# A change to a kernel

A Trainium2 kernel in Tile for eight cores. Each change is traced through the code before it is run; then its result is given, and at the end why.

## The inputs

From the reference program:

~~~python
kernel_name = 'mk_macaron_d1_jaxref_r8_b66e17'
~~~

The reference program's inputs, by name, type and shape, before any split over the cores:

~~~text
L0_attn_x: bfloat16 [4, 512, 128]
L0_attn_ln1_g: bfloat16 [128]
L0_attn_ln1_b: bfloat16 [128]
L0_attn_wq: bfloat16 [128, 128]
L0_attn_wk: bfloat16 [128, 128]
L0_attn_wv: bfloat16 [128, 128]
L0_attn_wo: bfloat16 [128, 128]
L0_attn_ln2_g: bfloat16 [128]
L0_attn_ln2_b: bfloat16 [128]
L0_attn_w1: bfloat16 [128, 512]
L0_attn_w2: bfloat16 [512, 128]
L0_ffn_router_W: bfloat16 [128, 8]
L0_ffn_router_b: bfloat16 [8]
L0_ffn_W1: bfloat16 [8, 128, 512]
L0_ffn_b1: bfloat16 [8, 512]
L0_ffn_W2: bfloat16 [8, 512, 128]
L0_ffn_b2: bfloat16 [8, 128]
~~~

## The kernel

This version passes the check below. Parts that the changes do not touch are left out, as marked.

~~~python
from concourse import mybir, bass
from concourse.libnrt import PhysicalAddress, logical_to_physical_core_id, get_dma_mask_from_physical
BF = mybir.dt.bfloat16
F32 = mybir.dt.float32
U32 = mybir.dt.uint32
I8 = mybir.dt.int8
ALU = mybir.AluOpType
ACT = mybir.ActivationFunctionType
AX = mybir.AxisListType
POOL = mybir.EngineType.Pool
D, E, FF, H, T = 128, 8, 512, 16, 128
EPS = 1e-5
EPS2 = EPS * EPS / (1.0 + EPS)
PIECES = [(0, 256), (256, 128), (384, 128)]
STT = ["f00", "f01", "a0", "a1", "b0", "b1", "f10", "f11"]
EPS6 = 9.98377799987793e-07
LN2 = 0.6931471805599453
PE = mybir.EngineType.PE
TURNED = (1,)
MODE = "AADADADD"
FOURS, LATE = [[0, 1, 2, 3], [4, 5, 6, 7]], [[0, 1, 2, 3], [4, 5], [6], [7]]
GROUPS = {"00": FOURS, "01": LATE, "10": FOURS, "11": LATE}
DSET = [e for e in range(8) if MODE[e] == "D"]
def input_shard_spec():
    return {"L0_attn_x": ("core_a", ("core_b", "hbm"), None)}
def _phys(arm, rank):
    lg = arm.logical - arm.logical % 8 + rank
    return logical_to_physical_core_id(lg, arm.node_id_4, trn_type="TRN2")
def _transfer(src, dst, core, mask, sem):
    pa = PhysicalAddress.from_phys(core)
    return bass.RemoteDMATransfer(
        dma_engine_mask=mask, srcs=[src],
        dsts=[bass.Dst(dst, rid=pa.rid, pnc=pa.pnc, write_sem=sem.sem)])
def send_group(cc, arm, src, dst, ranks, sem, per):
    ps = _phys(arm, arm.logical % 8)
    taken, out = 0, []
    for r in ranks:
        pd = _phys(arm, r)
        free = get_dma_mask_from_physical(ps, pd) & ~taken
        mine = [e for e in range(16) if free >> e & 1][:per]
        assert len(mine) == per
        m = sum(1 << e for e in mine)
        taken |= m
        out.append(_transfer(src, dst, pd, m, sem))
    cc.remote_dma_fused(out)
def send_home(cc, arm, src, own, at, sem):
    r = arm.logical % 8
    ps, pd = _phys(arm, r), _phys(arm, 0)
    if r == 0:
        cc.remote_dma_fused([_transfer(src[k], at(0, k), ps, m, sem) for k, m in enumerate((0x00FF, 0xFF00))])
        return
    legal = [e for e in range(16) if get_dma_mask_from_physical(ps, pd) >> e & 1]
    home = [sum(1 << legal[(4 * r + 2 * k + i) % len(legal)] for i in (0, 1)) for k in range(2)]
    cc.remote_dma_fused([_transfer(src[k], at(r, k), pd, home[k], sem) for k in range(2)] +
                        [_transfer(src[0], own(0), ps, 0xFFFF & ~sum(home), sem)])
    for i in range(1, 3):
        cc.remote_dma_fused([_transfer(src[0], own(i), ps, 0xFFFF, sem)])
PE_NS = 0.52
def pe(n, cols):
    return n * max(cols * PE_NS, 26)
def dve(n, src="p", acc=1.0):
    return ((62 if src == "p" else 66) + n / acc) / 0.96
def act(n, src="p", ptr=0):
    return ((61 if src == "p" else 112) + n) / 1.2 + 93 * ptr
LAT = {("D", "D"): 127, ("D", "P"): 175, ("D", "G"): 155, ("D", "A"): 150,
# ... lines 66 to 69 left out
    def __init__(self, alts, deps, alloc, uses, bonus):
        self.alts, self.deps, self.alloc, self.uses, self.bonus = alts, deps, alloc, uses, bonus
        self.outs, self.extra, self.after, self.shared = [], 0, 0, False
        self.eng = self.fn = self.start = self.end = None
class Sched:
    CAP = {"z": 5, "s": 5, "y": 4, "m": 2, "a": 4}
    LONG, LONG_CAP = "yma", 7
    def __init__(self, n):
        self.free = [(0.0, b) for b in range(n)]
        self.held = dict.fromkeys(self.CAP, 0)
        self.ops, self.made, self.bonus, self.names = [], {}, 0, {}
        self.bank_of, self.users, self.cls, self.last = {}, {}, {}, {}
    def at(self, token, ns):
        self.made[token] = ns
    def alias(self, token, *others):
        all_ = []
        for t in (token, *others):
            m = self.made.get(t, [])
            all_ += m if isinstance(m, list) else [m]
        self.made[token] = all_
    def op(self, alts, rd=(), wr=(), alloc=None, cls=None, uses=(), extra=0):
        deps = []
        for t in rd:
            m = self.made[t]
            deps += m if isinstance(m, list) else [m]
        o = Op(alts, [d for d in deps if isinstance(d, Op)], alloc, list(uses), self.bonus)
        o.after = max([d for d in deps if not isinstance(d, Op)], default=0)
        o.extra = extra
        for d in o.deps:
            d.outs.append(o)
        for t in wr:
            self.made[t] = o
        if alloc:
            self.cls[alloc] = cls
            o.uses.append(alloc)
        for u in o.uses:
            self.users.setdefault(u, []).append(o)
        n = self.names[wr[0]] = self.names.get(wr[0], 0) + 1
        o.name = wr[0] + "'" * (n - 1)
        self.ops.append(o)
        return o
    def ranks(self):
        for o in reversed(self.ops):
            own = min(a[1] for a in o.alts) + o.extra
            o.path = own + max([d.path + 160 for d in o.outs], default=0)
            o.bonus = max([o.bonus] + [d.bonus for d in o.outs if not d.shared])
            o.base = -(o.path + o.bonus)
    def run(self, order="", hold=False):
# ... lines 118 to 130 left out
        def ready(o, e):
            r = o.after
            for d in o.deps:
                if d.end is None:
                    return None
                r = max(r, d.end + d.extra + LAT[d.eng, e])
# ... lines 137 to 140 left out
            if o.alloc:
                c = self.cls[o.alloc]
                if not self.free or self.held[c] >= self.CAP[c] or (
                        c in self.LONG and sum(self.held[k] for k in self.LONG) >= self.LONG_CAP):
                    return None
                r = max(r, min(self.free)[0])
                if len(self.free) == 1 and any(w.rank < o.rank and all(d.end is not None for d in w.deps)
                                               for w in wants):
                    return None
            return r
        while left:
            nxt = []
            for e in "PDAG":
                if clock[e] > t + 1e-6:
                    nxt.append(clock[e])
                    continue
                best, soon = None, []
                for o in left:
                    mine = [a for a in o.alts if a[0] == e]
                    if not mine:
                        continue
                    r = ready(o, e)
                    if r is None:
                        continue
                    if r > t + 1e-6:
                        nxt.append(r)
                        if len(o.alts) == 1:
                            soon.append((r, o.rank))
                        continue
                    if len(o.alts) > 1 and any(
                            a[0] != e and max(clock[a[0]], ready(o, a[0])) + a[1] < t + mine[0][1] - 1 for a in o.alts):
                        nxt.append(t + 20)
                        continue
                    if best is None or o.rank < best[0].rank:
                        best = (o, mine[0])
                if best and not (hold and any(w < best[0].rank and r < t + 0.6 * best[1][1] for r, w in soon)):
                    o, a = best
                    o.eng, o.fn, o.start, o.end = e, a[2], t, t + a[1]
                    clock[e] = o.end
                    left.remove(o)
                    nxt.append(o.end)
                    if o.alloc:
                        b = min(self.free)
# ... lines 184 to 187 left out
                    for u in o.uses:
                        self.last[u] = (e, o.end)
                        if all(x.end is not None for x in self.users[u]):
                            self.held[self.cls[u]] -= 1
                            self.free.append((max(x.end for x in self.users[u]) + 150, self.bank_of[u]))
            later = [n for n in nxt if n > t + 1e-6]
            if left:
# ... lines 195 to 198 left out
    def keep_warm(self, fn, first, gap=330, ns=270):
        held = []
        for name, b in self.bank_of.items():
            us = self.users[name]
            held.append((b, min(u.start for u in us) - 50, max(u.end for u in us) + 150))
        pes = [o for o in self.ops if o.eng == "P"]
        new, t = [], first
        for o in pes + [None]:
            if o is None:
                break
            while t > 0 and o.start - t >= gap:
                ok = [b for b in range(8) if not any(h[0] == b and h[1] < t + ns and h[2] > t for h in held)]
                if ok:
                    d = Op([], [], None, [], 0)
                    d.eng, d.start, d.end, d.fn = "P", t, t + ns, (lambda b=ok[-1]: fn(b))
                    new.append(d)
                t += ns
            t = max(t, o.end)
        self.ops = sorted(self.ops + new, key=lambda o: o.start)
        return self.ops
def kernel(tc, ins, outs):
    nc = tc.nc
    x, out = ins["L0_attn_x"], outs[0]
    I = {k[3:]: v for k, v in ins.items()}
    V, A, G, P = nc.vector, nc.scalar, nc.gpsimd, nc.tensor
# ... lines 224 to 226 left out
    ):
        banks = [pp.tile([128, 512], F32, name=f"bank{i}") for i in range(8)]
        S = Sched(8)
        def sb(name, shape, dt=F32):
            return cp.tile(shape, dt, name=name)
        def bank(name, dt=F32):
            b = banks[S.bank_of[name]][:]
            return b if dt == F32 else b.bitcast(dt)
# ... lines 235 to 239 left out
        rb = sb("rb", [T, E], BF)
        b2n = sb("b2n", [128, D], BF)
        V.memset(b1n[:].bitcast(F32), 0.0)
        V.memset(b2n[:].bitcast(F32), 0.0)
        wqkv = sb("wqkv", [D, 3, D], BF)
        lnp = sb("lnp", [4, D], BF)
# ... lines 246 to 261 left out
        for k in range(0, E, 2):
            nc.sync.dma_start(out=w1[:, k:k + 2, :], in_=w1d[:, k:k + 2, :])
            if k == 0:
                A.dma_start(out=rb[:], in_=I["ffn_router_b"][None, :].broadcast_to([T, E]))
                A.dma_start(out=b2n[:E], in_=I["ffn_b2"][:, :])
            nc.sync.dma_start(out=w2[:, k:k + 2], in_=w2d[:, k:k + 2])
        for i, n in enumerate(("wk", "wv", "wq")):
# ... lines 269 to 279 left out
        for k in range(4):
            S.at(f"w1{k}", 3500 + 1600 * k)
            S.at(f"w2{k}", 4300 + 1600 * k)
        for n, ns in (("b1n", 3600), ("rw", 2600), ("rb", 4300), ("b2n", 5100), ("wqkv", 9700), ("lnp", 10300),
                      ("wo", 11200), ("aw1", 11800), ("aw2", 12200), ("w1r", 16500), ("rwp", 18000), ("rw0", 18000)):
            S.at(n, ns)
# ... lines 286 to 317 left out
        x0 = [sb(f"x0{t}", [T, 1]) for t in range(2)]
        pick = [sb(f"pick{t}", [T, D]) for t in range(2)]
        x3 = [sb(f"x3{t}", [T, D]) for t in range(2)]
        ve = [sb(f"ve{t}", [T, D + H], BF) for t in range(2)]
        with tc.manual_schedule():
# ... lines 323 to 340 left out
            for _ in range(7):
                P.matmul(banks[7][:], lhsT=junk[:, 0:128], rhs=junk[:], start=True, stop=True)
        seen = {}
        def passes(key, total, ap, pairs):
            for l, r in pairs:
                n = seen[key] = seen.get(key, 0) + 1
                P.matmul(ap, lhsT=l, rhs=r, start=n == 1, stop=n == total)
        def pe_op(n, cols, fn, **k):
            return S.op([("P", pe(n, cols), fn)], **k)
        def ve_op(ns, fn, **k):
            return S.op([("D", ns, fn)], **k)
        def copy_op(o, name, n, dt=F32, p=128, scale=None, **k):
            src = lambda: bank(name, dt)[:p, :n]
            return S.op([("D", dve(n, acc=2 if dt == BF else 1), lambda: V.tensor_copy(out=o, in_=src())),
                         ("A", act(n), lambda: A.copy(o, src()))], uses=[name], **k)
        def stats(key, src, tok, uses=()):
            st, mv = stt[:, STT.index(key), :], sb("mv" + key, [T, 2])
            ve_op(202, lambda: V.bn_stats(out=st[:, :6], in_=src()), rd=[tok] + (["mvf00"] if key == "f01" else []), wr=["st" + key], uses=uses)
            ve_op(75, lambda: V.bn_aggr(out=mv[:], in_=st), rd=["st" + key], wr=["mv" + key])
            return mv
        def rstd(key, mv, mvtok, more=None):
            r = sb("rs" + key, [T, 1])
            c = mv[:, 1:2]
            if more:
                c = sb("rc" + key, [T, 1])[:]
                ve_op(69, lambda: V.tensor_scalar(out=c, in0=mv[:, 1:2], scalar1=more, scalar2=None, op0=ALU.add),
                      rd=[mvtok], wr=["rc" + key])
            S.op([("G", 505, lambda: G.tensor_tensor(out=r[:], in0=c, in1=nhalf[:], op=ALU.pow))],
                 rd=["rc" + key if more else mvtok], wr=["rs" + key])
            return r
        def norm(key, src, tok, mv, mvtok, r, rtok, dt, pool=False, uses=(), o=None):
            c = 1 if o else 0
            o = o or sb("nrm" + key, [T, D], dt)
            f = lambda eng: lambda: eng.tensor_scalar(out=o[:, c:], in0=src()[:, c:], scalar1=mv[:, 0:1], scalar2=r[:],
                                                      op0=ALU.subtract, op1=ALU.mult)
            alts = [("D", 318 if dt == F32 or c else 223, f(V))] + ([("G", 763, f(G))] if pool else [])
            S.op(alts, rd=[tok, mvtok, rtok], wr=["nrm" + key], uses=uses)
            return o
        def transposed(key, src, tok):
            pe_op(1, 128, lambda: P.transpose(out=bank("T" + key, BF)[:, :128], in_=src[:], identity=ident[:]),
                  rd=[tok], wr=["T" + key], alloc="T" + key, cls="s")
        def gains(i, later):
            S.op([("D", 163, lambda: V.tensor_scalar(out=gc[i][:], in0=cen[:], scalar1=lnT[:, 2 * i:2 * i + 1],
                                                     scalar2=10.0 if i else (1.0 + EPS) ** -0.5,
                                                     op0=ALU.mult, op1=ALU.mult))], rd=["cen", "lnT0"] + later, wr=[f"gc{i}"])
            S.op([("G", 250, lambda: G.tensor_copy(out=bb[i][:], in_=lnT[:, 2 * i + 1:2 * i + 2].broadcast_to([128, 128])))],
                 rd=["lnT0"] + later, wr=[f"bb{i}"])
        def mlp_weights():
            gains(1, ["kvs0"])
            pe_op(1, 512, lambda: P.matmul(bank("aw1g")[:], lhsT=gc[1][:], rhs=aw1[:], start=True, stop=True),
                  rd=["gc1", "aw1"], wr=["aw1gP"], alloc="aw1g", cls="s")
            copy_op(aw1g[:], "aw1g", 512, rd=["aw1gP"], wr=["aw1g"])
            pe_op(1, 512, lambda: P.matmul(bank("bu")[:], lhsT=bb[1][:], rhs=aw1[:], start=True, stop=True),
                  rd=["bb1", "aw1"], wr=["buP"], alloc="bu", cls="s")
            S.op([("D", dve(512), lambda: V.tensor_scalar(out=bu10[:], in0=bank("bu"), scalar1=10.0, scalar2=None, op0=ALU.mult)),
                  ("A", act(512), lambda: A.activation(bu10[:], bank("bu"), ACT.Copy, scale=10.0))],
                 rd=["buP"], wr=["bu10"], uses=["bu"])
        def consts():
            S.bonus = 0
            def b1_t():
                for c in range(4):
                    P.transpose(out=bank("b1t", BF)[:, c * E:(c + 1) * E], in_=b1n[:E, c::4], identity=ident[:E, :E])
            pe_op(4, 32, b1_t, rd=["b1n"], wr=["b1tp"], alloc="b1t", cls="s")
            ve_op(98, lambda: V.tensor_copy(out=b1t[:].rearrange("p e c -> p c e"),
                                            in_=bank("b1t", BF)[:, :32].rearrange("p (c e) -> p c e", e=E)),
                  rd=["b1tp"], wr=["b1t"], uses=["b1t"])
            ve_op(85, lambda: V.tensor_scalar(out=nb1[:], in0=b1t[:], scalar1=-1.0, scalar2=None, op0=ALU.mult),
                  rd=["b1t"], wr=["nb1"])
            def late_ones():
                for tile_, v in ((oneb[:], 1.0), (one[:, 0, :], 1.0 / 128), (one[:, 1, :], 0.0), (one[:, 2, :], 1.0 / 128),
                                 (eps_row[:], 0.0),
                                 (eps_row[0:1], EPS6), (eps_row[32:33], 1e-6 - EPS6)):
                    G.memset(tile_, v)
            S.op([("G", 900, late_ones)], rd=["rsf01"], wr=["ones"])
            S.op([("G", 80, lambda: G.iota(iota8[:], pattern=[[1, E]], base=0, channel_multiplier=0))],
                 rd=["rsf01"], wr=["iota"])
            def head_mask():
                G.memset(hm[:], 1.0)
                G.affine_select(out=hm[:], in_=hm[:], compare_op=ALU.is_ge, fill=0.0,
                                base=0, pattern=[[-8, H]], channel_multiplier=1)
                G.affine_select(out=hm[:], in_=hm[:], compare_op=ALU.is_ge, fill=0.0,
                                base=7, pattern=[[8, H]], channel_multiplier=-1)
                for t in range(2):
                    G.memset(ve[t][:, D:], 1.0)
            S.op([("G", 750, head_mask)], rd=["rsf01"], wr=["hm"])
            S.op([("G", 260, lambda: G.tensor_copy(out=mask[:, 0:D].rearrange("p (h e) -> p h e", e=8),
                                                   in_=hm[:].unsqueeze(2).broadcast_to([128, H, 8])))], rd=["hm"], wr=["m0"])
            S.op([("G", 110, lambda: G.tensor_copy(out=mask[:, D:], in_=hm[:]))], rd=["m0"], wr=["mask"])
            pe_op(1, 128, lambda: P.transpose(out=bank("lnp", BF)[:, :4], in_=lnp[:], identity=ident[:4, :4]),
                  rd=["lnp"], wr=["lnpT"], alloc="lnp", cls="s")
            ve_op(69, lambda: V.tensor_copy(out=lnT[:], in_=bank("lnp", BF)[:, :4]), rd=["lnpT"], wr=["lnT0"], uses=["lnp"])
            S.op([("G", 250, lambda: G.tensor_copy(out=ident32[:], in_=ident[:]))], rd=["rsf01"], wr=["ident32"])
            S.op([("D", 102, lambda: V.tensor_scalar(out=cen[:], in0=ident[:], scalar1=-1.0 / D, scalar2=None,
                                                     op0=ALU.add))], rd=["nb1"], wr=["cen"])
            gains(0, [])
            flat = lambda t: t[:].rearrange("p a b -> p (a b)")
            def b_kvq():
                P.matmul(bank("bkvq")[:, :384], lhsT=oneb[:], rhs=flat(one), start=True, stop=False)
                P.matmul(bank("bkvq")[:, :384], lhsT=bb[0][:], rhs=flat(wqkv), start=False, stop=True)
            pe_op(1, 384, lambda: P.matmul(bank("wkvq")[:, :384], lhsT=gc[0][:], rhs=flat(wqkv), start=True, stop=True),
                  rd=["gc0", "wqkv"], wr=["wkvqP"], alloc="wkvq", cls="s")
            copy_op(flat(wkvq), "wkvq", 384, rd=["wkvqP"], wr=["wkvq"])
            pe_op(2, 384, b_kvq, rd=["bb0", "wqkv", "ones"], wr=["bkvqP"], alloc="bkvq", cls="s")
            copy_op(flat(bkvq), "bkvq", 384, rd=["bkvqP"], wr=["bkvq"])
        def ffn2_weights():
            for e in range(E):
                for f in range(2):
                    at = slice(f * 256, f * 256 + 256)
                    sub = lambda eng, e=e, at=at: eng.tensor_tensor(out=w1p[:, e, at], in0=w1[:, e, at], in1=w1r[:, e, at], op=ALU.subtract)
                    S.op([("D", 202, lambda sub=sub: sub(V)), ("G", 623, lambda sub=sub: sub(G))], rd=["w1r", f"w1{e // 2}"],
                         wr=[f"w1s{e}{f}"])
            for k in range(0, E, 2):
                S.op([("G", 10, lambda k=k: nc.sync.dma_start(out=w1p[0:1, k:k + 2], in_=I["ffn_b1"][k:k + 2].unsqueeze(0)))],
                     rd=[f"w1s{e}{f}" for e in range(k, k + 2) for f in range(2)], wr=[f"w1p{k}"], extra=2300)
        def ffn_in(t, src, tok, w, uses=()):
            q = f"{w}{t}"
            mv = stats("f" + q, src, tok, uses)
            r = rstd("f" + q, mv, "mvf" + q)
            xn = norm("f" + q, src, tok, mv, "mvf" + q, r, "rsf" + q, BF, uses=uses,
                      o=xn1[t] if w else None)
            if w:
                S.op([("D", 190, lambda: V.tensor_scalar(out=x0[t][:], in0=x3[t][:, 0:1], scalar1=mv[:, 0:1], scalar2=r[:],
                                                        op0=ALU.subtract, op1=ALU.mult)),
                      ("G", 339, lambda: G.tensor_scalar(out=x0[t][:], in0=x3[t][:, 0:1], scalar1=mv[:, 0:1], scalar2=r[:],
                                                         op0=ALU.subtract, op1=ALU.mult))],
                     rd=[f"x3s_{t}", "mvf" + q, "rsf" + q], wr=["x0" + q])
            if w:
                transposed("f" + q, xn, "nrmf" + q)
            else:
                pe_op(1, 128, lambda: P.matmul(bank("Tf" + q)[:, :128], lhsT=xn[:], rhs=perm[:], start=True, stop=True),
                      rd=["nrmf" + q], wr=["Tf" + q], alloc="Tf" + q, cls="s")
            xT = sb("xT" + q, [D, T], BF)
            copy_op(xT[:], "Tf" + q, 128, BF if w else F32, rd=["Tf" + q], wr=["xT" + q])
            return xT, xn
        def ffn(t, src, tok, w, otile, otok, xT, xn):
            q = f"{w}{t}"
            turned = w == 0 and t in TURNED
            lg, mx = sb("lg" + q, [T, E]), sb("mx" + q, [T, 8])
            ix, oh, ohf = sb("ix" + q, [T, 8], U32), ohs[q], sb("ohf" + q, [T, E])
            ex, sm, pr, nm = sb("ex" + q, [T, E]), sb("sm" + q, [T, 1]), sb("pr" + q, [T, 1]), sb("nm" + q, [T, 1])
            gT = sb("gT" + q, [128, T], BF)
            pe_op(1, 8, lambda: P.matmul(bank("lp" + q)[:, :E], lhsT=xT[:], rhs=(rwp if w else rw)[:], start=True, stop=True),
                  rd=["xT" + q, "rwp" if w else "rw"], wr=["lp" + q], alloc="lp" + q, cls="s")
            if w:
                ve_op(138, lambda: V.scalar_tensor_tensor(out=lg[:], in0=rw0[:], scalar=x0[t][:], in1=bank("lp" + q)[:, :E],
                                                         op0=ALU.mult, op1=ALU.add),
                      rd=["lp" + q, "rw0", "x0" + q], wr=["lg" + q], uses=["lp" + q])
            else:
                ve_op(77, lambda: V.tensor_tensor(out=lg[:], in0=bank("lp" + q)[:, :E], in1=rb[:], op=ALU.add),
                      rd=["lp" + q, "rb"], wr=["lg" + q], uses=["lp" + q])
            ve_op(77, lambda: V.max(out=mx[:], in_=lg[:]), rd=["lg" + q], wr=["mx" + q])
            ve_op(77, lambda: V.max_index(out=ix[:], in_max=mx[:], in_values=lg[:]), rd=["mx" + q, "lg" + q], wr=["ix" + q])
            if w:
                ohi = sb("ohi" + q, [T, E], U32)
                ve_op(77, lambda: V.tensor_tensor(out=ohi[:], in0=iota8[:], in1=ix[:, 0:1].broadcast_to([T, E]), op=ALU.is_equal),
                      rd=["ix" + q, "iota"], wr=["ohi" + q])
            else:
                ve_op(77, lambda: V.tensor_tensor(out=ohf[:], in0=iota8[:], in1=ix[:, 0:1].broadcast_to([T, E]), op=ALU.is_equal),
                      rd=["ix" + q, "iota"], wr=["ohf" + q])
            if w == 0:
                S.op([("G", 151, lambda: G.tensor_scalar(out=nm[:], in0=mx[:, 0:1], scalar1=-1.0, scalar2=LN2,
                                                         op0=ALU.mult, op1=ALU.add))], rd=["mx" + q], wr=["nm" + q])
                S.op([("A", 286, lambda: A.activation(ex[:], lg[:], ACT.Exp, bias=nm[:], accum_out=sm[:]))],
                     rd=["nm" + q, "lg" + q], wr=["sm" + q])
            else:
                dl = sb("dl" + q, [T, E])
                S.op([("G", 281, lambda: G.tensor_scalar(out=dl[:], in0=lg[:], scalar1=mx[:, 0:1], scalar2=LN2,
                                                         op0=ALU.subtract, op1=ALU.add))], rd=["mx" + q, "lg" + q], wr=["dl" + q])
                for i in (0, 4):
                    S.op([("G", 980, lambda i=i: G.tensor_tensor(out=ex[:, i:i + 4], in0=ee[:, i:i + 4],
                                                                 in1=dl[:, i:i + 4], op=ALU.pow))],
                         rd=["dl" + q] + (["ex" + q] if i else []), wr=["ex" + q])
                ve_op(75, lambda: V.reduce_sum(out=sm[:], in_=ex[:], axis=AX.X), rd=["ex" + q], wr=["sm" + q])
            ve_op(75, lambda: V.reciprocal(out=pr[:], in_=sm[:]), rd=["sm" + q], wr=["pr" + q])
            g, gtok, gb = (ohi, "ohi" + q, oh) if w else (ohf, "ohf" + q, oh)
            if w == 0:
                g, gb, gtok = sb("g" + q, [T, E]), gbs[t], "g" + q
                ve_op(133, lambda: V.tensor_scalar(out=g[:], in0=ohf[:], scalar1=pr[:], scalar2=None, op0=ALU.mult),
                      rd=["ohf" + q, "pr" + q], wr=["g" + q])
            S.op([("G", 150, lambda: G.tensor_copy(out=gb[:, :E], in_=g[:]))], rd=[gtok], wr=["gb" + q])
            pe_op(1, 128, lambda: P.transpose(out=bank("gp" + q, BF)[:, :T], in_=gb[:], identity=ident[:]),
                  rd=["gb" + q], wr=["gp" + q], alloc="gp" + q, cls="s")
            copy_op(gT[:], "gp" + q, T, BF, rd=["gp" + q], wr=["gT" + q])
            starts = []
            for group in GROUPS[q]:
                ytok = []
                Y = f"y{q}{group[0]}"
                for k, e in enumerate(group):
                    Z = f"z{q}{e}"
                    h = sb(f"h{q}{e}", [128, 4, T], BF)
                    def l1(Z=Z, e=e):
                        for c in range(4):
                            P.matmul(bank(Z)[:, c * T:(c + 1) * T], lhsT=(w1p if w else w1)[:, e, c::4], rhs=xT[:], start=True, stop=True)
                    pe_op(4, 128, l1, rd=["xT" + q] + ([f"w1s{e}0", f"w1s{e}1", f"w1p{e // 2 * 2}"] if w else [f"w1{e // 2}"]), wr=[Z], alloc=Z, cls="z")
                    parts = [f"h{Z}0"]
                    if w:
                        S.op([("D", dve(4 * T), lambda Z=Z, h=h: V.tensor_scalar(
                                  out=h[:].rearrange("p c t -> p (c t)"), in0=bank(Z), scalar1=0.0, scalar2=None, op0=ALU.max)),
                              ("A", act(4 * T), lambda Z=Z, h=h: A.activation(
                                  h[:].rearrange("p c t -> p (c t)"), bank(Z), ACT.Relu))],
                             rd=[Z], wr=[f"h{Z}0"], uses=[Z])
                    elif MODE[e] == "D":
                        ve_op(dve(4 * T), lambda Z=Z, h=h, e=e: V.tensor_tensor(
                            out=h[:], in0=bank(Z).rearrange("p (c t) -> p c t", t=T),
                            in1=nb1[:, e, :].unsqueeze(2).broadcast_to([128, 4, T]), op=ALU.max),
                            rd=[Z, "nb1"], wr=[f"h{Z}0"], uses=[Z])
                    else:
                        for c0 in (0, 2):
                            def relu(Z=Z, h=h, c0=c0, e=e):
                                for c in (c0, c0 + 1):
                                    A.activation(h[:, c, :], bank(Z)[:, c * T:(c + 1) * T], ACT.Relu, bias=b1t[:, e, c:c + 1])
                            S.op([("A", 2 * act(T, "p", 1), relu)], rd=[Z, "b1t"], wr=[f"h{Z}{c0}"], uses=[Z])
                        parts.append(f"h{Z}2")
                    ytok.append(f"Y{Z}")
                    def l2(h=h, e=e, k=k, Y=Y):
                        for c in range(4):
                            P.matmul(bank(Y)[:, k * D:(k + 1) * D], lhsT=h[:, c, :], rhs=w2[:, e, c, :],
                                     start=c == 0, stop=c == 3)
                    pe_op(4, 128, l2, rd=parts + [f"w2{e // 2}"] + ([ytok[0]] if k else []), wr=[f"Y{Z}"],
                          **(dict(alloc=Y, cls="y") if k == 0 else dict(uses=[Y])))
                if w:
                    for k, e in enumerate(group):
                        ve_op(198, lambda k=k, e=e, Y=Y: V.copy_predicated(
                            out=pick[t][:], mask=ohi[:, e:e + 1].broadcast_to([T, D]), data=bank(Y)[:, k * D:(k + 1) * D]),
                            rd=ytok + ["ohi" + q], wr=[f"pick{q}{e}"], uses=[Y])
                    continue
                for k in range(0, len(group), 2):
                    es = group[k:k + 2]
                    e0, n = es[0], len(es)
                    starts.append(e0)
                    yg = sb(f"yg{q}{e0}", [T, n, D], BF)
                    def gate_v(yg=yg, Y=Y, k=k, e0=e0, n=n):
                        V.tensor_tensor(out=yg[:], in0=bank(Y)[:, k * D:(k + n) * D].rearrange("p (k d) -> p k d", d=D),
                                        in1=g[:, e0:e0 + n].unsqueeze(2).broadcast_to([T, n, D]), op=ALU.mult)
                    def gate_a(yg=yg, Y=Y, k=k, e0=e0, n=n):
                        for i in range(n):
                            A.activation(yg[:, i, :], bank(Y)[:, (k + i) * D:(k + i + 1) * D], ACT.Copy, scale=g[:, e0 + i:e0 + i + 1])
                    S.op([("D", dve(n * D), gate_v), ("A", n * act(D, "p", 1), gate_a)], rd=ytok + [gtok],
                         wr=[f"yg{q}{e0}"], uses=[Y])
                    later = e0 != GROUPS[q][0][0]
                    pe_op(n, 128, lambda yg=yg, n=n: passes("acc" + q, 10, bank("acc" + q)[:, :D], [
                        (ident[:], yg[:, i, :]) for i in range(n)]), rd=[f"yg{q}{e0}"] + ([f"acc{q}0"] if later else []),
                        wr=[f"acc{q}{e0}"],
                        **(dict(uses=["acc" + q]) if later else dict(alloc="acc" + q, cls="a")))
                    if turned:
                        pe_op(n, 128, lambda yg=yg, n=n: passes("act" + q, 10, bank("act" + q)[:, :T], [
                            (yg[:, i, :], ident[:]) for i in range(n)]),
                            rd=[f"yg{q}{e0}"] + ([f"act{q}0"] if later else []), wr=[f"act{q}{e0}"],
                            **(dict(uses=["act" + q]) if later else dict(alloc="act" + q, cls="a")))
            if q == "00":
                for e in DSET:
                    def b1w2(e=e):
                        for c in range(4):
                            P.matmul(bank("bp")[:, e:e + 1], lhsT=w2[:, e, c, :], rhs=nb1[:, e, c:c + 1], start=c == 0, stop=c == 3)
                    pe_op(4, 1, b1w2, rd=["nb1", f"w2{e // 2}"] + (["bp%d" % DSET[0]] if e != DSET[0] else []), wr=[f"bp{e}"],
                          **(dict(alloc="bp", cls="s") if e == DSET[0] else dict(uses=["bp"])))
                e0 = DSET[0]
                while e0 in DSET:
                    e1 = next(e for e in range(e0, 9) if e not in DSET)
                    ve_op(73, lambda e0=e0, e1=e1: V.tensor_scalar(out=b2c[:, e0:e1], in0=bank("bp")[:, e0:e1], scalar1=-1.0,
                                                                   scalar2=None, op0=ALU.mult),
                          rd=[f"bp{e}" for e in DSET], wr=[f"b2c{e0}"], uses=["bp"])
                    e0 = next((e for e in DSET if e > e1), None)
                def b2_all():
                    P.matmul(bank("b2e")[:, :D], lhsT=ident[:], rhs=b2n[:], start=True, stop=False)
                    P.matmul(bank("b2e")[:, :D], lhsT=b2c[:], rhs=ident[:], start=False, stop=True)
                pe_op(2, 128, b2_all, rd=["b2n"] + [k for k in S.made if k.startswith("b2c")], wr=["b2eP"], alloc="b2e", cls="s")
                copy_op(b2e[:], "b2e", D, rd=["b2eP"], wr=["b2e"])
            if w:
                x3b = sb(f"x3b{t}", [T, D])
                pe_op(1, 128, lambda: P.matmul(bank("b2" + q)[:, :D], lhsT=gT[:], rhs=b2n[:], start=True, stop=True),
                      rd=["gT" + q, "b2n"], wr=["b2" + q], alloc="b2" + q, cls="s")
                ve_op(263, lambda: V.scalar_tensor_tensor(out=x3b[:], in0=bank("b2" + q)[:, :D], scalar=pr[:], in1=src,
                                                          op0=ALU.mult, op1=ALU.add), rd=["b2" + q, "pr" + q, tok], wr=["x3b" + q], uses=["b2" + q])
                ve_op(263, lambda: V.scalar_tensor_tensor(out=otile[:], in0=pick[t][:], scalar=pr[:], in1=x3b[:],
                                                          op0=ALU.mult, op1=ALU.add),
                      rd=["x3b" + q] + [f"pick{q}{e}" for e in range(E)], wr=[otok])
                return
            pe_op(1, 128, lambda: passes("acc" + q, 10, bank("acc" + q)[:, :D], [(gT[:], b2e[:])]),
                  rd=["gT" + q, "b2e", f"acc{q}0"], wr=[f"accb{q}"], uses=["acc" + q])
            if turned:
                pe_op(2, 128, lambda: passes("act" + q, 10, bank("act" + q)[:, :T], [(b2e[:], gT[:]), (xb[:, t, :], perm[:])]),
                      rd=["gT" + q, "b2e", f"act{q}0"], wr=[f"actb{q}"], uses=["act" + q])
                S.alias(f"actb{q}", *[f"act{q}{e}" for e in starts])
            pe_op(1, 128, lambda: passes("acc" + q, 10, bank("acc" + q)[:, :D], [(perm[:], xb[:, t, :])]),
                  rd=[f"acc{q}0"], wr=[otok], uses=["acc" + q])
            S.alias(otok, *[f"acc{q}{e}" for e in starts], f"accb{q}")
        def attention(t):
            q, X = f"{t}", f"acc0{t}"
            tok = f"x1_{t}"
            src = lambda: bank(X)[:, :D]
            x1T, x1 = sb("x1T" + q, [D, T], BF), sb("x1" + q, [T, D])
            mv = stats("a" + q, src, tok, [X])
            copy_op(x1[:], X, D, rd=[tok, "st" + "a" + q], wr=["x1s" + q])
            if t in TURNED:
                copy_op(x1T[:], f"act0{t}", T, rd=[f"actb0{t}"], wr=["x1T" + q])
            else:
                x1h = sb("x1h" + q, [T, D], BF)
                copy_op(x1h[:], X, D, rd=[tok], wr=["x1h" + q])
                transposed("a" + q, x1h, "x1h" + q)
                copy_op(x1T[:], "Ta" + q, 128, BF, rd=["Ta" + q], wr=["x1T" + q])
            r2 = rstd("a" + q, mv, "mva" + q)
            pe_op(1, 128, lambda: P.matmul(bank("k" + q)[:, :D], lhsT=x1T[:], rhs=wkvq[:, 0, :], start=True, stop=True),
                  rd=["x1T" + q, "wkvq"], wr=["kP" + q], alloc="k" + q, cls="z")
            pe_op(1, 256, lambda: P.matmul(bank("vq" + q)[:, :2 * D], lhsT=x1T[:],
                                           rhs=wkvq[:, 1:3, :].rearrange("p a b -> p (a b)"), start=True, stop=True),
                  rd=["x1T" + q, "wkvq"], wr=["vqP" + q], alloc="vq" + q, cls="z")
            def scaled(nm, o, src_bank, at, i):
                ve_op(263, lambda: V.scalar_tensor_tensor(out=o, in0=bank(src_bank)[:, at:at + D], scalar=r2[:],
                                                          in1=bkvq[:, i, :], op0=ALU.mult, op1=ALU.add),
                      rd=["kP" + q if i == 0 else "vqP" + q, "rsa" + q, "bkvq"], wr=[nm + q], uses=[src_bank])
            def phi(nm, k1):
                ex, o = sb(f"e{nm}{q}", [T, D]), sb(f"p{nm}{q}", [T, D], BF)
                S.op([("A", act(128, "s", 1), lambda: A.activation(ex[:], k1[:], ACT.Exp, bias=neg1[:]))],
                     rd=[nm + q], wr=[f"e{nm}{q}"])
                ve_op(202, lambda: V.scalar_tensor_tensor(out=o[:], in0=ex[:], scalar=1.0, in1=k1[:],
                                                          op0=ALU.min, op1=ALU.max),
                      rd=[f"e{nm}{q}", nm + q], wr=[f"p{nm}{q}"])
                return o
# ... lines 660 to 663 left out
            pk = phi("k", k1)
            pe_op(1, 144, lambda: P.matmul(bank("kvp" + q)[:, :D + H], lhsT=pk[:], rhs=ve[t][:], start=True, stop=True),
                  rd=["pk" + q, "ve" + q], wr=["kvp" + q], alloc="kvp" + q, cls="s")
            ve_op(219, lambda: V.tensor_tensor(out=kvs[t][:], in0=bank("kvp" + q)[:, :D + H], in1=mask[:], op=ALU.mult),
                  rd=["kvp" + q, "mask"], wr=["kvs" + q], uses=["kvp" + q])
            S.op([("G", 300, lambda: exchange(t))], rd=["kvs" + q], wr=["kvr" + q], extra=1700)
# ... lines 670 to 672 left out
            r1 = rstd("h" + q, mv, "mva" + q, EPS - EPS2)
            hf = norm("h" + q, lambda: x1[:], "x1s" + q, mv, "mva" + q, r1, "rsh" + q, F32, pool=True)
            x1hf = sb("x1hf" + q, [T, D])
            S.op([("G", 409, lambda: G.tensor_tensor(out=x1hf[:], in0=x1[:], in1=hf[:], op=ALU.add))],
                 rd=["x1s" + q, "nrmh" + q], wr=["x1hf" + q])
            if t == 1:
                S.op([("A", 1450, lambda: A.activation(tiny[:], tiny[:], ACT.Gelu_apprx_tanh))],
                     rd=["eq0", "eq1", "ek0", "ek1", "sm00", "sm01"], wr=["gelu"]).shared = True
            return hf, x1hf, pq
        def attention_out(t, hf, x1hf, pq, x3):
            q = f"{t}"
            pe_op(1, 50, lambda: P.matmul(bank("den" + q)[:, :H], lhsT=oneb[:], rhs=eps_row[:], start=True, stop=False),
                  rd=["pqT" + q, "ones"], wr=["nde" + q], alloc="den" + q, cls="a")
            def mm_den():
                for s in range(4):
                    P.matmul(bank("den" + q)[:, :H], lhsT=pq[:], rhs=kvr[t][:, s, D:], start=False, stop=s == 3)
            def mm_num():
                for s in range(4):
                    P.matmul(bank("num" + q)[:, :D], lhsT=pq[:], rhs=kvr[t][:, s, :D], start=s == 0, stop=s == 3)
            pe_op(4, 50, mm_den, rd=["kvr" + q, "pqT" + q, "nde" + q], wr=["den" + q], uses=["den" + q])
            pe_op(4, 128, mm_num, rd=["den" + q], wr=["num" + q], alloc="num" + q, cls="s")
            rd, at = sb("rd" + q, [T, H]), sb("at" + q, [T, D], BF)
            ve_op(165, lambda: V.reciprocal(out=rd[:], in_=bank("den" + q)[:, :H]), rd=["den" + q], wr=["rd" + q],
                  uses=["den" + q])
            ve_op(202, lambda: V.tensor_tensor(out=at[:].rearrange("p (h e) -> p h e", e=8),
                                               in0=bank("num" + q)[:, :D].rearrange("p (h e) -> p h e", e=8),
                                               in1=rd[:].unsqueeze(2).broadcast_to([T, H, 8]), op=ALU.mult),
                  rd=["rd" + q, "num" + q], wr=["at" + q], uses=["num" + q])
            transposed("o" + q, at, "at" + q)
# ... lines 702 to 707 left out
            M = "mo" + q
# ... lines 709 to 722 left out
            for h, (f0, n) in enumerate(PIECES):
                U, W = f"u{q}{h}", slice(f0, f0 + n)
                pe_op(1, n, lambda U=U, W=W, n=n: P.matmul(bank(U)[:, :n], lhsT=x2T[:], rhs=aw1g[:, W], start=True, stop=True),
                      rd=["x2T" + q, "aw1g"], wr=[U], alloc=U, cls="z")
                ve_op(65 + dve(n), lambda U=U, W=W, n=n: V.scalar_tensor_tensor(
                          out=qi[:, W], in0=bank(U)[:, :n], scalar=r[:], in1=bu10[:, W], op0=ALU.mult, op1=ALU.add),
                      rd=[U, "rsb" + q, "bu10"], wr=["qi" + U], uses=[U])
                S.op([("A", act(n, "s"), lambda W=W: A.activation(ga[:, W], qi[:, W], ACT.Gelu_apprx_tanh, scale=0.1))],
                     rd=["qi" + U, "gelu"], wr=["ga" + U])
                def t_ga(U=U, W=W, n=n):
                    for c in range(n // 128):
                        P.transpose(out=bank("G" + U, BF)[:, c * 128:(c + 1) * 128],
                                    in_=ga[:, W][:, c * 128:(c + 1) * 128], identity=ident[:])
                pe_op(n // 128, 128, t_ga, rd=["ga" + U], wr=["GT" + U], alloc="G" + U, cls="z")
                copy_op(gaT[:, f0 // 128:(f0 + n) // 128, :].rearrange("p c t -> p (c t)"), "G" + U, n, BF, rd=["GT" + U], wr=["gaT" + U])
                pe_op(n // 128, 128, lambda f0=f0, n=n: passes(M, 6, bank(M)[:, :D], [
                    (gaT[:, c, :], aw2[:, c, :]) for c in range(f0 // 128, (f0 + n) // 128)]), rd=["gaT" + U, "aw2", "mob" + q],
                    wr=["mo" + U], uses=[M])
            S.alias(f"x3_{t}", *[f"mou{q}{h}" for h in range(len(PIECES))])
            copy_op(x3[:], M, D, rd=[f"x3_{t}"], wr=[f"x3s_{t}"])
        with tc.collective(replica_groups=[list(range(8))],
                           shared_outs=[a[:] for a in (*kvr, *og)], sems=4) as cc:
            sems = cc.sems
            def exchange(t):
                for arm in tc.SwitchCoreId([POOL]):
                    r = arm.logical % 8
                    g = r // 4 * 4
                    send_group(cc, arm, kvs[t][:], kvr[t][:, r - g, :], range(g, g + 4), sems[t], 4)
                cc.wait_inc(sems[t], 16, acquire=[kvr[t][:]])
            def gather(t):
                def at(r, k):
                    return og[t][r % 2 * 64:r % 2 * 64 + 64, r // 2, k, :]
                for arm in tc.SwitchCoreId([POOL]):
                    send_home(cc, arm, [yo[t][64 * k:64 * k + 64, :] for k in range(2)], lambda i: at(i, 0), at, sems[2 + t])
                cc.wait_inc(sems[2 + t], 44, acquire=[og[t][:]])
                ov = out.rearrange("(g t) (j p s) d -> p g t j (s d)", g=2, t=2, j=2, s=2)
                for g, e in enumerate((nc.sync, A if t else nc.sync)):
                    e.dma_start(out=ov[:, g, t], in_=og[t][:, 2 * g:2 * g + 2].rearrange("p j s d -> p j (s d)"))
            got, xT = [], []
            for t in range(2):
                S.bonus = 40000 * (1 - t)
                xT.append(ffn_in(t, lambda t=t: xb[:, t, :], "x", 0))
            S.bonus = 0
            consts()
            for t in range(2):
                S.bonus = 40000 * (1 - t)
                ffn(t, None, "x", 0, None, f"x1_{t}", *xT[t])
                got.append(attention(t))
            S.bonus = 40000
            mlp_weights()
# ... lines 773 to 782 left out
            S.run()
            order = S.keep_warm(lambda b: P.matmul(banks[b][:], lhsT=junk[:, 0:128], rhs=junk[:], start=True, stop=True), 5000)
            with tc.manual_schedule():
                for o in order:
                    o.fn()
~~~

## The check

Each version is built for the chip and then run in the instruction-level simulator with its race detector on. The run must end, and the outputs must be finite and agree with the reference within bounds. A version can fail by a data race, a semaphore race, a deadlock, NaN or inf, wrong values, a read of memory that it has not written, or a refusal by the build. The simulator fills memory that was never written with NaN and refuses most reads of bytes that still belong to an earlier tile. Tile gives a tile its slot at its first write; tiles of one tag take their slots in the order in which the code first writes them, while other ready work may be reordered; a deadlock over slots is found when the kernel is built.

## Change 1, to the kernel above

~~~diff
--- before.py
+++ after.py
@@ -412,6 +412,9 @@
                                  (eps_row[0:1], EPS6), (eps_row[32:33], 1e-6 - EPS6)):
                     G.memset(tile_, v)
             S.op([("G", 900, late_ones)], rd=["rsf01"], wr=["ones"])
+            for t_ in range(2):
+                if GROUPS[f"1{t_}"] is LATE:
+                    S.op([("G", 200, lambda t_=t_: G.memset(pick[t_][:], 0.0))], rd=["rsf01"], wr=[f"pick{t_}"])
             S.op([("G", 80, lambda: G.iota(iota8[:], pattern=[[1, E]], base=0, channel_multiplier=0))],
                  rd=["rsf01"], wr=["iota"])
             def head_mask():
@@ -522,6 +525,17 @@
                   rd=["gb" + q], wr=["gp" + q], alloc="gp" + q, cls="s")
             copy_op(gT[:], "gp" + q, T, BF, rd=["gp" + q], wr=["gT" + q])
             starts = []
+            if w:
+                x3b = sb(f"x3b{t}", [T, D])
+                pe_op(1, 128, lambda: P.matmul(bank("b2" + q)[:, :D], lhsT=gT[:], rhs=b2n[:], start=True, stop=True),
+                      rd=["gT" + q, "b2n"], wr=["b2" + q], alloc="b2" + q, cls="s")
+                ve_op(263, lambda: V.scalar_tensor_tensor(out=x3b[:], in0=bank("b2" + q)[:, :D], scalar=pr[:], in1=src,
+                                                          op0=ALU.mult, op1=ALU.add), rd=["b2" + q, "pr" + q, tok], wr=["x3b" + q], uses=["b2" + q])
+                lone = [g_[0] for g_ in GROUPS[q] if len(g_) == 1]
+                if lone:
+                    gl = sb("gl" + q, [T, E])
+                    ve_op(73, lambda: V.tensor_scalar(out=gl[:], in0=ohi[:], scalar1=pr[:], scalar2=None, op0=ALU.mult),
+                          rd=["ohi" + q, "pr" + q], wr=["gl" + q])
             for group in GROUPS[q]:
                 ytok = []
                 Y = f"y{q}{group[0]}"
@@ -558,11 +572,26 @@
                                      start=c == 0, stop=c == 3)
                     pe_op(4, 128, l2, rd=parts + [f"w2{e // 2}"] + ([ytok[0]] if k else []), wr=[f"Y{Z}"],
                           **(dict(alloc=Y, cls="y") if k == 0 else dict(uses=[Y])))
+                if w and len(group) == 1:
+                    e = group[0]
+                    to, totok = (otile, otok) if group is GROUPS[q][-1] else (sb(f"x3c{q}{e}", [T, D]), f"x3c{q}{e}")
+                    fr, frtok = sums[-1]
+                    ve_op(263, lambda to=to, fr=fr, e=e, Y=Y: V.scalar_tensor_tensor(out=to[:], in0=bank(Y)[:, :D], scalar=gl[:, e:e + 1], in1=fr[:],
+                                                              op0=ALU.mult, op1=ALU.add), rd=ytok + [frtok, "gl" + q], wr=[totok], uses=[Y])
+                    sums.append((to, totok))
+                    continue
                 if w:
                     for k, e in enumerate(group):
-                        ve_op(198, lambda k=k, e=e, Y=Y: V.copy_predicated(
+                        ve_op(202, lambda k=k, e=e, Y=Y: V.copy_predicated(
                             out=pick[t][:], mask=ohi[:, e:e + 1].broadcast_to([T, D]), data=bank(Y)[:, k * D:(k + 1) * D]),
-                            rd=ytok + ["ohi" + q], wr=[f"pick{q}{e}"], uses=[Y])
+                            rd=ytok + ["ohi" + q] + ([f"pick{q}{e - 1}"] if e else [f"pick{t}"] if lone else []), wr=[f"pick{q}{e}"], uses=[Y])
+                    if not lone or GROUPS[q].index(group) + 1 == GROUPS[q].index([lone[0]]):
+                        if lone or group is GROUPS[q][-1]:
+                            to, totok = (sb(f"x3c{q}", [T, D]), f"x3c{q}") if lone else (otile, otok)
+                            ve_op(263, lambda to=to: V.scalar_tensor_tensor(out=to[:], in0=pick[t][:], scalar=pr[:], in1=x3b[:],
+                                                                          op0=ALU.mult, op1=ALU.add),
+                                  rd=["x3b" + q, f"pick{q}{e}"], wr=[totok])
+                            sums = [(to, totok)]
                     continue
                 for k in range(0, len(group), 2):
                     es = group[k:k + 2]
@@ -607,14 +636,6 @@
                 pe_op(2, 128, b2_all, rd=["b2n"] + [k for k in S.made if k.startswith("b2c")], wr=["b2eP"], alloc="b2e", cls="s")
                 copy_op(b2e[:], "b2e", D, rd=["b2eP"], wr=["b2e"])
             if w:
-                x3b = sb(f"x3b{t}", [T, D])
-                pe_op(1, 128, lambda: P.matmul(bank("b2" + q)[:, :D], lhsT=gT[:], rhs=b2n[:], start=True, stop=True),
-                      rd=["gT" + q, "b2n"], wr=["b2" + q], alloc="b2" + q, cls="s")
-                ve_op(263, lambda: V.scalar_tensor_tensor(out=x3b[:], in0=bank("b2" + q)[:, :D], scalar=pr[:], in1=src,
-                                                          op0=ALU.mult, op1=ALU.add), rd=["b2" + q, "pr" + q, tok], wr=["x3b" + q], uses=["b2" + q])
-                ve_op(263, lambda: V.scalar_tensor_tensor(out=otile[:], in0=pick[t][:], scalar=pr[:], in1=x3b[:],
-                                                          op0=ALU.mult, op1=ALU.add),
-                      rd=["x3b" + q] + [f"pick{q}{e}" for e in range(E)], wr=[otok])
                 return
             pe_op(1, 128, lambda: passes("acc" + q, 10, bank("acc" + q)[:, :D], [(gT[:], b2e[:])]),
                   rd=["gT" + q, "b2e", f"acc{q}0"], wr=[f"accb{q}"], uses=["acc" + q])
~~~

### Trace

**Step 1. The diff, hunk by hunk.**
- `consts()`: a GpSimd op that memsets `pick[t_]` to 0.0 when `GROUPS[f"1{t_}"] is LATE`, giving token `pick{t_}`.
- `ffn`, before the group loop: the `b2`+q matmul and `x3b` move up. New SBUF tile `gl`, [128, 8] fp32, equals `ohi * pr`, made only if some group has one expert.
- Group loop, lone groups: a `scalar_tensor_tensor` from `bank(Y)` adds `gl[:, e] * Y` to the previous sum. New tiles are `x3c{q}{e}`, and the last sum goes to `otile`.
- Group loop, other groups: `copy_predicated` ops become a token chain. The sum `pick * pr + x3b` goes to `x3c{q}` or `otile`.
- Tail: the old `b2`, `x3b` and final-sum ops go; `return` stays.
No semaphore and no DMA is altered.

**Step 2. The memset.** `GROUPS["10"]` is FOURS and `GROUPS["11"]` is LATE, so only `pick[1]` is memset, under token `pick1`. The loop lambda binds `t_=t_`. It reads `rsf01`, which exists because both `ffn_in(..., 0)` calls precede `consts()`. `pick` is allocated with `sb(f"pick{t}", [T, D])`, in SBUF, so GpSimd may write it. Token names `pick0`/`pick1` do not equal `pick100..pick107` or `pick110..pick115`.

**Step 3. Run q = "10".** `lone` is `[]`. Group [0,1,2,3]: e=0 gets no extra dependency, and e=1 reads `pick100`, up to e=3 reading `pick102`. `not lone` is true, but `group is GROUPS[q][-1]` is false, so no sum. Group [4,5,6,7]: e=4 reads `pick103`, e=7 reads `pick106`. Now `group is GROUPS[q][-1]`, so the sum writes `otile` under `otok`, reading `x3b10` and `pick107`.
Can `pick[0]`, not memset, leave NaN in the sum? The one-hot `ohi` selects `ix[:, 0]` of eight experts, and all eight copies run, so each row is replaced once before the sum. The chain ending in `pick107` stands for all eight copies. Closed.

**Step 4. Run q = "11".** `lone` is `[6, 7]`. Group [0,1,2,3]: e=0 reads `pick1`; index 0+1 is not index([6]) = 2, no sum. Group [4,5]: index 1+1 = 2, so the sum goes to `x3c11`, reading `x3b11` and `pick115`; `sums = [(x3c11, "x3c11")]`. Group [6]: not last, so `x3c116 = Y6 * gl[:,6] + x3c11`. Group [7]: last, so `otile = Y7 * gl[:,7] + x3c116` under `otok`. `sums` is therefore set before its first `sums[-1]`.
A row routed to expert 6 matches no mask of 0 to 5. Its `pick` holds the memset zero, ordered by `pick1`, so no NaN enters. Its first sum is `x3b`, then `pr * Y6`, then plus 0 times a finite Y7. A row routed to expert 2 gets `pr * Y2 + x3b` and two zeros. The result matches the old expression.

**Step 5. Is `gl` really pr times one-hot?** `ohi` is U32 from `is_equal`. Could a true hold a float bit pattern? The same `ohi` is copied to bf16 `gb`, transposed and used as the gate for `b2n`, so its true must be integer 1 for that gate to be right. The Trainium skill says VectorE converts integer operands to fp32, exact below 2^24. So `gl` is pr or 0. The `pr` scalar is a [P, 1] fp32 operand; legal. The `pr{q}` and `ohi{q}` tokens are both made before this point.

**Step 6. Moved `x3b`.** It reads `gT` (token made by `copy_op` just above), `b2n`, `pr`, `src` and `tok`; all exist by then. Bank `b211` keeps its two users, the matmul and the `scalar_tensor_tensor`, so it is freed as before. The removed block's waits were `x3b` and every `pick`; the new sums carry the first as `x3b` + q and the picks by the chain.

**Step 7. Operands of the lone sum.** `in0` is fp32 PSUM, `scalar` is an SBUF column of `gl`, `in1` is SBUF. The PSUM page permits one PSUM tensor input per VectorE instruction, and pointer scalars do not count. All start at partition 0, so the VectorE quadrant rule is met. Lambdas bind `to, fr, e, Y`; `gl`, `pr` and `x3b` are closures of one `ffn` call, so late binding is harmless. Added space is 32 + 512 + 512 bytes per partition, small.

**Step 8. Bank lifetimes.** Each lone group allocates `y116` or `y117` at its `l2` with k = 0, and the sum is in `users` through `uses=[Y]`. The bank goes back only after it, so no later tile overwrites Y early. Emission is sorted by start, and each dependency ends before its reader starts, so the emitted order has no cycle.

**Step 9. Can the planner itself stick?** The chain makes `y114`, `y116` and `y117` wait for picks from `y110`. With CAP `y` = 4, four later Y banks held while both `y100` and `y110` wait would be a stall. Against it, `ranks()` gives `o.path` the full remaining chain, so expert 0's `l2` and its layer before it have the longest path and the lowest rank value within a token half. Early groups are thus favoured when several are ready. The bonuses of the second FFN stand in the lines left out, as do parts of `ready` and `run`; they are not guessed at. This remains a small possibility, not a shown fault.

**Step 10. Forecast.** No certain fault was found. The riskiest new access is the sum reading `pick[1]` in rows of experts 6 and 7, which no mask writes. It is closed by `G.memset(pick[t_][:], 0.0)` with `[f"pick{t}"] if lone` on the first copy. The remaining doubt is the planner's bank order of step 9. The change is expected to pass.

Verdict before the run: it passes the check (chance of passing: 88 in 100).

### Result

The version passed the check.

## Why change 1 passed

A near version read memory that it had not written, or went out of bounds:

~~~text
concourse.bass_interp.WorkerFailure: Worker process crashed during simulation: 1 (exit code 1), 2 (exit code 1), 3 (exit code 1), 4 (exit code 1), 5 (exit code 1), 6 (exit code 1), 7 (exit code 1), 8 (exit code 1)
Worker 1 raised RuntimeError: Attempt to read data for sbuf tensor pick1_203 (id: 70) accessed memory that's partially uninitialized
(The other workers' errors are in this exception's `raised`, and on stderr.)
~~~

From that version to this one:

~~~diff
--- before.py
+++ after.py
@@ -413,4 +413,7 @@
                     G.memset(tile_, v)
             S.op([("G", 900, late_ones)], rd=["rsf01"], wr=["ones"])
+            for t_ in range(2):
+                if GROUPS[f"1{t_}"] is LATE:
+                    S.op([("G", 200, lambda t_=t_: G.memset(pick[t_][:], 0.0))], rd=["rsf01"], wr=[f"pick{t_}"])
             S.op([("G", 80, lambda: G.iota(iota8[:], pattern=[[1, E]], base=0, channel_multiplier=0))],
                  rd=["rsf01"], wr=["iota"])
@@ -582,5 +585,5 @@
                         ve_op(202, lambda k=k, e=e, Y=Y: V.copy_predicated(
                             out=pick[t][:], mask=ohi[:, e:e + 1].broadcast_to([T, D]), data=bank(Y)[:, k * D:(k + 1) * D]),
-                            rd=ytok + ["ohi" + q] + ([f"pick{q}{e - 1}"] if e else []), wr=[f"pick{q}{e}"], uses=[Y])
+                            rd=ytok + ["ohi" + q] + ([f"pick{q}{e - 1}"] if e else [f"pick{t}"] if lone else []), wr=[f"pick{q}{e}"], uses=[Y])
                     if not lone or GROUPS[q].index(group) + 1 == GROUPS[q].index([lone[0]]):
                         if lone or group is GROUPS[q][-1]:
~~~

For token half 1, `GROUPS["11"]` is `LATE`, so experts 6 and 7 are no longer copied into `pick[1]`; only experts 0 to 5 reach it through `V.copy_predicated`. A row routed to 6 or 7 matches none of those six masks, yet the sum `in0=pick[t][:], scalar=pr[:], in1=x3b[:]` reads all of `pick[1]`. The old kernel had no such gap: it copied all eight experts before its final sum, so every row was replaced once.

Two lines keep the new version right: `G.memset(pick[t_][:], 0.0)` writes every byte of `pick[1]`, and `[f"pick{t}"] if lone` makes the first copy depend on it. The later copies form a chain ending in `pick115`, which the sum reads. Those rows then give `pr*0 + x3b`, and `gl[:, e:e + 1]` adds `pr*Y` for the chosen lone expert.

The near version lacks exactly the memset and that dependency. Its message, "sbuf tensor pick1_203 ... partially uninitialized", names that tile; the reading instruction is not named, but this sum is the only op in the printed code that takes `pick[1]` as an input, and the old kernel's copies into a `pick` never written before passed. The rule is the checker's: most reads of bytes never written are refused, this sum's among them. `pick[0]` needs no memset, since `GROUPS["10"]` is `FOURS` and all eight copies run.

On a chip. No chip run of this version is shown, and a pass in the simulator leaves that open.

The trace in hindsight. The forecast was right. Step 4 decided it, with step 2 for the memset and its token: rows of experts 6 and 7 match no mask, and `pick1` orders the zero before the first copy. Step 3 rightly closed `pick[0]` by all eight copies. Step 5 inferred the integer value of `ohi` from its use as the gate for `b2n`; the pass agrees with it. Step 9 rested partly on left-out lines of `ready` and `run`; the pass settles that the planner did not stick in this build. The message of the near version confirms that step 10 named the right access as the riskiest.

To carry over. When some cases of a predicated copy are moved to another path, check who writes the rows that no remaining mask covers before the whole tile is read, and that the first copy is ordered after that write.
